# Input projection of the later groups as half-height matmuls over two PSUM banks, with the PE waits and the two SiLU reads that go with it

A Trainium2 kernel in raw Bass, reviewed for correctness before it was run.

## The reference

~~~python
import numpy as np
import jax
import jax.numpy as jnp
def _softmax(x, axis=-1):
    return jax.nn.softmax(x, axis=axis)
def _gelu(x):
    return jax.nn.gelu(x, approximate=True)
def _silu(x):
    return jax.nn.silu(x)
def _sigmoid(x):
    return jax.nn.sigmoid(x)
def _layernorm(x, axis=-1, eps=1e-05):
    m = jnp.mean(x, axis=axis, keepdims=True)
    v = jnp.var(x, axis=axis, keepdims=True)
    return (x - m) / jnp.sqrt(v + eps)
def _scatter_add(tgt, idx, src, axis=0):
    return tgt.at[idx].add(src)
def _segment_sum(src, seg, n):
    return jax.ops.segment_sum(src, seg, n)
kernel_name = 'mk_conv_attn_hybrid_d2_conv_nchw256_r4_436eb7'
def setup_inputs(seed: int=0):
    np.random.seed(seed)
    _w = jnp.asarray
    def _rec_inputs():
        import jax
        import jax.numpy as jnp
        _gk = jax.random.key(seed)
        x = -0.0003929 + 0.9999 * jax.random.normal(jax.random.fold_in(_gk, 1), (16, 64, 16, 16), jnp.float32)
        return x
    x = _rec_inputs()
    def _L0_conv_setup():
        import jax, jax.numpy as jnp
        import numpy as np
        B, D, LP, P = (16, 64, 16, 16)
        N = 64
        F = LP * P
        HID = 128
        NODE_SLICES = {'A': (0, 32), 'B': (32, 48), 'C': (48, 64)}
        EDGE_TYPES = [('A', 'B'), ('B', 'A'), ('A', 'C'), ('C', 'A'), ('B', 'C'), ('C', 'B'), ('A', 'A'), ('B', 'B'), ('C', 'C')]
        E = len(EDGE_TYPES)
        ks = jax.random.split(jax.random.key(seed), 8)
        s = lambda fan: 1.0 / np.sqrt(fan)
        return {'x': jax.random.normal(ks[0], (B, D, LP, P), jnp.float32), 'W1': jax.random.normal(ks[1], (D, N), jnp.float32) * s(D), 'b1': jnp.zeros((N,), jnp.float32), 'Wl': jax.random.normal(ks[2], (E, F, HID), jnp.float32) * s(F), 'bl': jnp.zeros((E, HID), jnp.float32), 'Wr': jax.random.normal(ks[3], (E, F, HID), jnp.float32) * s(F), 'Wf': jax.random.normal(ks[4], (HID, F), jnp.float32) * s(HID), 'bf': jnp.zeros((F,), jnp.float32), 'W2': jax.random.normal(ks[5], (N, D), jnp.float32) * s(N), 'b2': jnp.zeros((D,), jnp.float32), 'period': P}
    _L0_conv_all = _L0_conv_setup()
    _L0_conv_in = {k: v for k, v in _L0_conv_all.items() if k in ('W1', 'b1', 'Wl', 'bl', 'Wr', 'Wf', 'bf', 'W2', 'b2')}
    del _L0_conv_all
    def _L1_attn_setup():
        import jax, jax.numpy as jnp
        import numpy as np
        B, T, D = (4, 1024, 64)
        EXPAND, D_STATE = (2, 16)
        INNER = D * EXPAND
        key = jax.random.key(seed)
        ks = jax.random.split(key, 8)
        s = 0.02
        return {'x': jax.random.normal(ks[0], (B, T, D), jnp.float32), 'W_in': jax.random.normal(ks[1], (D, 2 * INNER), jnp.float32) * s, 'b_in': jnp.zeros((2 * INNER,), jnp.float32), 'W_conv': jax.random.normal(ks[2], (INNER, INNER), jnp.float32) * s, 'b_conv': jnp.zeros((INNER,), jnp.float32), 'A_log': jax.random.normal(ks[3], (INNER, D_STATE), jnp.float32) * 0.01, 'W_bc': jax.random.normal(ks[4], (INNER, 2 * D_STATE), jnp.float32) * s, 'b_bc': jnp.zeros((2 * D_STATE,), jnp.float32), 'W_dt': jax.random.normal(ks[5], (INNER, INNER), jnp.float32) * s, 'b_dt': jnp.zeros((INNER,), jnp.float32), 'W_out': jax.random.normal(ks[6], (INNER, D), jnp.float32) * s, 'b_out': jnp.zeros((D,), jnp.float32)}
    _L1_attn_all = _L1_attn_setup()
    _L1_attn_in = {k: v for k, v in _L1_attn_all.items() if k in ('W_in', 'b_in', 'W_conv', 'b_conv', 'A_log', 'W_bc', 'b_bc', 'W_dt', 'b_dt', 'W_out', 'b_out')}
    del _L1_attn_all
    def _L1_ffn_setup():
        import jax, jax.numpy as jnp
        import numpy as np
        TOP_K = 2
        LN_EPS = 1e-05
        key = jax.random.key(seed)
        ks = jax.random.split(key, 8)
        B, S, D, E, H = (16, 256, 64, 8, 256)
        x = jax.random.normal(ks[0], (B, S, D), dtype=jnp.float32)
        Wr = jax.random.normal(ks[1], (D, E), dtype=jnp.float32) * 0.1
        br = jnp.zeros((E,), dtype=jnp.float32)
        ln_g = jnp.ones((E, D), dtype=jnp.float32)
        ln_b = jnp.zeros((E, D), dtype=jnp.float32)
        W1 = jax.random.normal(ks[2], (E, D, H), dtype=jnp.float32) * (1.0 / np.sqrt(D))
        b1 = jnp.zeros((E, H), dtype=jnp.float32)
        W2 = jax.random.normal(ks[3], (E, H, D), dtype=jnp.float32) * (1.0 / np.sqrt(H))
        b2 = jnp.zeros((E, D), dtype=jnp.float32)
        return {'x': x, 'Wr': Wr, 'br': br, 'ln_g': ln_g, 'ln_b': ln_b, 'W1': W1, 'b1': b1, 'W2': W2, 'b2': b2}
    _L1_ffn_all = _L1_ffn_setup()
    _L1_ffn_in = {k: v for k, v in _L1_ffn_all.items() if k in ('Wr', 'br', 'ln_g', 'ln_b', 'W1', 'b1', 'W2', 'b2')}
    del _L1_ffn_all
    return {'x': x, 'L0_conv_W1': _L0_conv_in['W1'], 'L0_conv_b1': _L0_conv_in['b1'], 'L0_conv_Wl': _L0_conv_in['Wl'], 'L0_conv_bl': _L0_conv_in['bl'], 'L0_conv_Wr': _L0_conv_in['Wr'], 'L0_conv_Wf': _L0_conv_in['Wf'], 'L0_conv_bf': _L0_conv_in['bf'], 'L0_conv_W2': _L0_conv_in['W2'], 'L0_conv_b2': _L0_conv_in['b2'], 'L1_attn_W_in': _L1_attn_in['W_in'], 'L1_attn_b_in': _L1_attn_in['b_in'], 'L1_attn_W_conv': _L1_attn_in['W_conv'], 'L1_attn_b_conv': _L1_attn_in['b_conv'], 'L1_attn_A_log': _L1_attn_in['A_log'], 'L1_attn_W_bc': _L1_attn_in['W_bc'], 'L1_attn_b_bc': _L1_attn_in['b_bc'], 'L1_attn_W_dt': _L1_attn_in['W_dt'], 'L1_attn_b_dt': _L1_attn_in['b_dt'], 'L1_attn_W_out': _L1_attn_in['W_out'], 'L1_attn_b_out': _L1_attn_in['b_out'], 'L1_ffn_Wr': _L1_ffn_in['Wr'], 'L1_ffn_br': _L1_ffn_in['br'], 'L1_ffn_ln_g': _L1_ffn_in['ln_g'], 'L1_ffn_ln_b': _L1_ffn_in['ln_b'], 'L1_ffn_W1': _L1_ffn_in['W1'], 'L1_ffn_b1': _L1_ffn_in['b1'], 'L1_ffn_W2': _L1_ffn_in['W2'], 'L1_ffn_b2': _L1_ffn_in['b2']}
def reference(x, L0_conv_W1, L0_conv_b1, L0_conv_Wl, L0_conv_bl, L0_conv_Wr, L0_conv_Wf, L0_conv_bf, L0_conv_W2, L0_conv_b2, L1_attn_W_in, L1_attn_b_in, L1_attn_W_conv, L1_attn_b_conv, L1_attn_A_log, L1_attn_W_bc, L1_attn_b_bc, L1_attn_W_dt, L1_attn_b_dt, L1_attn_W_out, L1_attn_b_out, L1_ffn_Wr, L1_ffn_br, L1_ffn_ln_g, L1_ffn_ln_b, L1_ffn_W1, L1_ffn_b1, L1_ffn_W2, L1_ffn_b2):
    import jax
    import jax.numpy as jnp
    def _L0_conv_ref(x, W1, b1, Wl, bl, Wr, Wf, bf, W2, b2, period):
        import jax, jax.numpy as jnp
        import numpy as np
        B, D, LP, P = (16, 64, 16, 16)
        N = 64
        F = LP * P
        HID = 128
        NODE_SLICES = {'A': (0, 32), 'B': (32, 48), 'C': (48, 64)}
        EDGE_TYPES = [('A', 'B'), ('B', 'A'), ('A', 'C'), ('C', 'A'), ('B', 'C'), ('C', 'B'), ('A', 'A'), ('B', 'B'), ('C', 'C')]
        E = len(EDGE_TYPES)
        b = x.shape[0]
        h = jnp.einsum('bdlp,dn->bnlp', x, W1) + b1[None, :, None, None]
        hf = h.reshape(b, N, -1)
        xt = {t: hf[:, lo:hi] for t, (lo, hi) in NODE_SLICES.items()}
        mu = {t: v.mean(axis=1) for t, v in xt.items()}
        contribs = {t: [] for t in NODE_SLICES}
        for i, (s_t, d_t) in enumerate(EDGE_TYPES):
            c = (mu[s_t] @ Wl[i] + bl[i])[:, None, :] + jnp.einsum('bnf,fh->bnh', xt[d_t], Wr[i])
            contribs[d_t].append(c)
        outs = []
        for t in ('A', 'B', 'C'):
            o = jnp.mean(jnp.stack(contribs[t]), axis=0)
            o = jax.nn.relu(o) @ Wf + bf
            outs.append(o)
        out = jnp.concatenate(outs, axis=1)
        out = out.reshape(b, N, -1, period)
        y = jnp.einsum('bnlp,nd->bdlp', out, W2) + b2[None, :, None, None]
        return y
    def _L1_attn_ref(x, W_in, b_in, W_conv, b_conv, A_log, W_bc, b_bc, W_dt, b_dt, W_out, b_out):
        import jax, jax.numpy as jnp
        import numpy as np
        B, T, D = (4, 1024, 64)
        EXPAND, D_STATE = (2, 16)
        INNER = D * EXPAND
        x_proj = x @ W_in + b_in
        x_main, x_gate = jnp.split(x_proj, 2, axis=-1)
        x_conv = jax.nn.silu(x_main @ W_conv + b_conv)
        A = -jnp.exp(A_log)
        x_bc = x_conv @ W_bc + b_bc
        B_proj, C_proj = jnp.split(x_bc, 2, axis=-1)
        dt = jax.nn.softplus(x_conv @ W_dt + b_dt)
        def scan_step(h, inputs):
            x_t, dt_t, B_t, C_t = inputs
            A_bar = jnp.exp(dt_t[..., None] * A)
            B_bar = dt_t[..., None] * B_t[:, None, :]
            h_new = A_bar * h + B_bar * x_t[..., None]
            y_t = (h_new * C_t[:, None, :]).sum(axis=-1)
            return (h_new, y_t)
        tm = lambda a: jnp.swapaxes(a, 0, 1)
        h0 = jnp.zeros((x.shape[0], INNER, D_STATE), x_conv.dtype)
        _, y_seq = jax.lax.scan(scan_step, h0, (tm(x_conv), tm(dt), tm(B_proj), tm(C_proj)))
        y = jnp.swapaxes(y_seq, 0, 1)
        y = y * jax.nn.silu(x_gate)
        return y @ W_out + b_out
    def _L1_ffn_ref(x, Wr, br, ln_g, ln_b, W1, b1, W2, b2):
        import jax, jax.numpy as jnp
        import numpy as np
        TOP_K = 2
        LN_EPS = 1e-05
        B, S, D = x.shape
        N = B * S
        xt = x.reshape(N, D)
        logits = xt @ Wr + br
        probs = jax.nn.softmax(logits, axis=-1)
        top_p, top_idx = jax.lax.top_k(probs, TOP_K)
        weights = top_p / top_p.sum(axis=-1, keepdims=True)
        mu = xt.mean(axis=-1, keepdims=True)
        var = ((xt - mu) ** 2).mean(axis=-1, keepdims=True)
        xn = (xt - mu) * jax.lax.rsqrt(var + LN_EPS)
        xe = xn[None, :, :] * ln_g[:, None, :] + ln_b[:, None, :]
        h = jax.nn.gelu(jnp.einsum('end,edh->enh', xe, W1) + b1[:, None, :], approximate=False)
        y = jnp.einsum('enh,ehd->end', h, W2) + b2[:, None, :]
        y_tok = jnp.transpose(y, (1, 0, 2))
        sel = jnp.take_along_axis(y_tok, top_idx[:, :, None], axis=1)
        out = (weights[:, :, None] * sel).sum(axis=1)
        return out.reshape(B, S, D)
    def _gn(v, G=32, eps=1e-05):
        B_, C_, H_, W_ = v.shape
        g = v.reshape(B_, G, C_ // G, H_, W_)
        m = jnp.mean(g, axis=(2, 3, 4), keepdims=True)
        s = jnp.var(g, axis=(2, 3, 4), keepdims=True)
        return ((g - m) / jnp.sqrt(s + eps)).reshape(v.shape)
    def _ln_c(v, eps=1e-06):
        m = jnp.mean(v, axis=1, keepdims=True)
        s = jnp.var(v, axis=1, keepdims=True)
        return (v - m) / jnp.sqrt(s + eps)
    def _ln_t(v, eps=1e-05):
        m = jnp.mean(v, axis=-1, keepdims=True)
        s = jnp.var(v, axis=-1, keepdims=True)
        return (v - m) / jnp.sqrt(s + eps)
    def _to_tokens(v):
        B_, C_, H_, W_ = v.shape
        return v.reshape(B_, C_, H_ * W_).transpose(0, 2, 1)
    def _from_tokens(t, like):
        B_, C_, H_, W_ = like.shape
        return t.transpose(0, 2, 1).reshape(B_, C_, H_, W_)
    x = x + _L0_conv_ref(_gn(x), L0_conv_W1, L0_conv_b1, L0_conv_Wl, L0_conv_bl, L0_conv_Wr, L0_conv_Wf, L0_conv_bf, L0_conv_W2, L0_conv_b2, 16)
    t = _to_tokens(x)
    t = t + _L1_attn_ref(_ln_t(t), L1_attn_W_in, L1_attn_b_in, L1_attn_W_conv, L1_attn_b_conv, L1_attn_A_log, L1_attn_W_bc, L1_attn_b_bc, L1_attn_W_dt, L1_attn_b_dt, L1_attn_W_out, L1_attn_b_out)
    t = t + _L1_ffn_ref(_ln_t(t), L1_ffn_Wr, L1_ffn_br, L1_ffn_ln_g, L1_ffn_ln_b, L1_ffn_W1, L1_ffn_b1, L1_ffn_W2, L1_ffn_b2)
    x = _from_tokens(t, x)
    return x
_drawn_inputs = setup_inputs
def setup_inputs(seed=0):
    import zlib
    import numpy as np
    out = dict(_drawn_inputs(seed))
    spreads = {'L0_conv_b1': (0.0, 0.1),
     'L0_conv_bl': (0.0, 0.1),
     'L0_conv_bf': (0.0, 0.1),
     'L0_conv_b2': (0.0, 0.1),
     'L1_attn_b_in': (0.0, 0.8),
     'L1_attn_b_conv': (0.0, 0.8),
     'L1_attn_b_bc': (0.0, 0.8),
     'L1_attn_b_dt': (0.0, 0.8),
     'L1_attn_b_out': (0.0, 2.0),
     'L1_ffn_br': (0.0, 2.0),
     'L1_ffn_ln_g': (1.0, 0.6),
     'L1_ffn_ln_b': (0.0, 0.8),
     'L1_ffn_b1': (0.0, 2.0),
     'L1_ffn_b2': (0.0, 2.0)}
    factors = {'L1_attn_W_in': 8.0,
     'L1_attn_W_conv': 8.0,
     'L1_attn_A_log': 8.0,
     'L1_attn_W_bc': 8.0,
     'L1_attn_W_dt': 8.0,
     'L1_attn_W_out': 8.0,
     'L1_ffn_Wr': 8.0,
     'L1_ffn_W1': 8.0,
     'L1_ffn_W2': 8.0}
    for name, (base, spread) in spreads.items():
        noise = np.random.default_rng([zlib.crc32(name.encode()), seed]).standard_normal(out[name].shape)
        drawn = base * np.exp(spread * noise) if base else spread * noise
        out[name] = jnp.asarray(drawn.astype(out[name].dtype))
    for name, factor in factors.items():
        out[name] = (out[name] * factor).astype(out[name].dtype)
    return out
~~~

## The kernel before

This version passed the check below.

Parts that the change does not touch are left out, as marked.

~~~python
import concourse.bass as bass
from concourse import mybir
from contextlib import ExitStack
B, D, HW = 16, 64, 256
HALF = B // 2
G = HALF
T = 2 * HW
HID, NODES, NE = 128, 64, 9
NODE = {"A": (0, 32), "B": (32, 48), "C": (48, 64)}
EDGES = [("A", "B"), ("B", "A"), ("A", "C"), ("C", "A"), ("B", "C"), ("C", "B"), ("A", "A"), ("B", "B"), ("C", "C")]
INNER, ST = 128, 16
BLK = INNER // ST
NBLK = INNER // BLK
SLOTS = NBLK // 2
CHUNKS = 4
BY_PE = (8, 9, 10, 11, 12, 13, 14, 15)
EXP, FH = 8, 256
KC = FH // 128
NROWS = EXP * KC + NE + 2 + 1 + 1 + 1 + EXP + 1 + EXP + EXP
EPS = 1e-5
R, _at = {}, 0
for _name, _n in (("b1", EXP * KC), ("bl", NE), ("b_in", 2), ("b_conv", 1), ("b_dt", 1),
# ... lines 23 to 26 left out
SEMS = """ld_x0 ld_x1 ld_rows ld_wgn ld_wr ld_wl ld_wf ld_wssm ld_ffn ld_dup
# ... lines 28 to 41 left out
def build(nc, x, cW1, cb1, Wl, bl, Wr, Wf, bf, cW2, cb2, W_in, b_in, W_conv, b_conv, A_log, W_bc, b_bc,
          W_dt, b_dt, W_out, b_out, fWr, fbr, ln_g, ln_b, W1, b1, W2, b2, out):
    fp32, f32r = mybir.dt.float32, mybir.dt.float32r
    ALU = mybir.AluOpType
    ACT = mybir.ActivationFunctionType
    AX = mybir.AxisListType.X
    dt_dram = nc.dram_tensor("dt_scratch", (2, BLK, NBLK, T), fp32, kind="Internal").ap()
    u_dram = nc.dram_tensor("u_scratch", (2, BLK, NBLK, T), fp32, kind="Internal").ap()
    ctx = ExitStack()
    with ctx:
        def sb(name, shape, dt=fp32):
            return ctx.enter_context(nc.sbuf_tensor(name, shape, dt))
        S = {n: ctx.enter_context(nc.semaphore(n)) for n in SEMS}
# ... lines 55 to 119 left out
        RING = 8
# ... lines 121 to 139 left out
            for d in shape:
                n *= d
            names = "abcd"[:len(shape)]
            view = buf[:, at:at + n]
            if len(shape) > 1:
                view = view.rearrange("p (" + " ".join(names) + ") -> p " + " ".join(names), **dict(zip(names[1:], shape[1:])))
            return view, at + n
        gn = hs[:, :, :, :].rearrange("p a b t -> p (a b t)")[:, 0:HALF * HW].rearrange("p (b f) -> p b f", b=HALF)
        buf0 = av[:, :, :].rearrange("p m t -> p (m t)")
        buf1 = ub[:, :, :].rearrange("p m t -> p (m t)")
        sel0 = hs[:, RING - 1, :, :].rearrange("p a t -> p (a t)")[:, 0:4 * 128].rearrange("p (m n) -> p m n", m=4)
        B0 = hs[:, RING - 2, 0, :]
        W1g = wbs[:, :, :]
        W1r = hb[:, :, :].rearrange("p r t -> p (r t)").rearrange("p (e f) -> p e f", e=EXP)
        Wrs_raw, at = within(buf0, 0, [NE, 2, HID])
        Wls, at = within(buf0, at, [NE, 2, HID])
        hT, at = within(buf0, at, [2, B, NODES])
        Wrsum, at = within(buf1, 0, [3, 2, HID])
        rT, at = within(buf1, at, [B, NODES])
        selWf, at = within(buf1[0:32], at, [EXP, 2, 64])
        Wfs, at = within(buf1, at, [HW])
        bfs, at = within(buf1, at, [HW])
        Wcv, at = within(buf1, at, [INNER])
        Asel, at = within(buf1, at, [ST, BLK])
        cb1s, at = within(buf1, at, [NODES])
        cW1bd, at = within(buf1, at, [2 * NODES])
        rows, at = within(buf1[0:NROWS], at, [128])
        assert at <= NBLK * T
        P = ctx.enter_context(nc.psum_tensor("P", [128, 8, 512], fp32))
        BB = 2
        XD, XA, XB, XC, YS = 3, 4, 5, 6, 7
        v = nc.vector
        a_ = nc.scalar
        pe = nc.tensor
        gp = nc.gpsimd
        chances = P[:, XC, 64:64 + 4 * EXP].rearrange("p (c e) -> p c e", e=EXP)
        def gbank(g):
            return XC if g < 2 else XB
        def node_edges(t):
            return [i for i, (_, d) in enumerate(EDGES) if d == t]
        xv = x.rearrange("(h b) d l w -> h d b (l w)", h=2)
        ov = out.rearrange("(h b) d l w -> h d b (l w)", h=2)
        block = ctx.enter_context(nc.Block())
        def step_out(eng, g, p):
            eng.wait_ge(S["dt"], g + 1)
            eng.dma_start(dt_dram[p].rearrange("e j t -> j e t"), dts[:, p, :]).then_inc(S["dt_out"], 16)
            eng.wait_ge(S["u"], g + 1)
            eng.dma_start(u_dram[p].rearrange("e j t -> j e t"), u[:, :]).then_inc(S["u_out"], 16)
        def loads(c, g):
            return 16 * (g if c == 0 else g + 1)
        def sp_spread(sp_, g, p):
            since(sp_, "dt_in1", 16 * (g - 1))
            since(sp_, "u_in3", 16 * (g - 1))
            if g != 1:
                step_out(sp_, g, p)
            if g == 0:
                sp_.wait_ge(S["res_ready"], 4)
            for c in range(CHUNKS):
                since(sp_, "scan", SLOTS * (g - 1) + 2 * c + 2)
                if g == 0 and c == 0:
                    continue
                if c == (g == 0):
                    sp_.wait_ge(S["dt_out"], 16 * (g + 1))
                if 4 * c not in BY_PE:
                    sp_.dma_start(av[:, 4 * c:4 * c + 4, :], rep(dt_dram[p][:, 4 * c:4 * c + 4, :], 0, ST)).then_inc(S[f"dt_in{c}"], 16)
                if c == (g == 0):
                    sp_.wait_ge(S["u_out"], 16 * (g + 1))
                sp_.dma_start(ub[:, 4 * c:4 * c + 4, :], rep(u_dram[p][:, 4 * c:4 * c + 4, :], 0, ST)).then_inc(S[f"u_in{c}"], 16)
        def sp_out(sp_, g, p):
            sp_.wait_ge(S["acc"], EXP * (g + 1))
            for h in range(2):
                sp_.dma_start(ov[h, :, g:g + 1, :], acc[64 * h:64 * h + 64, p:p + 1, :]).then_inc(S["out_sem"], 16)
        @block.sync
        def _(sp_):
# ... lines 214 to 230 left out
            row("bl", bl)
            sp_.dma_start(rows[R["b_in"]:R["b_in"] + 1, :], b_in[0:INNER].unsqueeze(0)).then_inc(S["ld_rows"], 16)
            sp_.dma_start(rows[R["b_in"] + 1:R["b_in"] + 2, :].rearrange("p (q c e) -> p q c e", q=4, c=4),
                          b_in[INNER:2 * INNER].rearrange("(c q e) -> q c e", c=4, q=4).unsqueeze(0)).then_inc(S["ld_rows"], 16)
            row("b_conv", b_conv.unsqueeze(0))
            row("b_dt", b_dt.unsqueeze(0))
# ... lines 237 to 258 left out
        def step_input(eng, by, g, p):
            eng.wait_ge(S["sp_ln"], g + 1)
            eng.wait_ge(S["sp_relu"], g + 1)
            since(eng, "dt_out", 16 * (g - 1))
            since(eng, "dlo", g - 1)
            by.tensor_tensor(dts[:, p, :], rl[:, :], sp[:, :], ALU.add).then_inc(S["dt"], 1)
            eng.wait_ge(S["dt"], g + 1)
            by.tensor_tensor(u[:, :], dts[:, p, :], xc[:, p, :], ALU.mult).then_inc(S["u"], 1)
        def pool_restart(eng, g, c):
            if 4 * c not in BY_PE:
                since(eng, f"dt_in{c}", loads(c, g))
            gp.memset(av[:, 4 * c:4 * c + 4, :].rearrange("p m (h f) -> p m h f", h=2)[:, :, :, 0:1], 0.0).then_inc(S["col0"], 1)
        def pool_slot(eng, g, p, n):
            eng.wait_ge(S["scan"], SLOTS * g + n + 1)
            if n == 0:
                eng.wait_ge(S["cs"], g + 1)
            at = (SLOTS * g + n) % RING
            gp.tensor_tensor(hs[:, at, :, :], hs[:, at, :, :],
# ... lines 277 to 311 left out
        def _(eng):
# ... lines 313 to 320 left out
            gp.memset(selS[:, :, :], 0.0).then_inc(S["k_zero"], 1)
            gp.memset(Wzs[:, :, :], 0.0).then_inc(S["k_zero"], 1)
            gp.memset(Wgs[:, :, :], 0.0).then_inc(S["k_zero"], 1)
            eng.wait_ge(S["k_zero"], 10)
            for h in range(2):
# ... lines 326 to 332 left out
            gp.affine_select(out=gsel[:, :], in_=gsel[:, :], compare_op=ALU.is_ge, fill=0.0, base=0,
                             pattern=[[-BLK, NBLK]], channel_multiplier=1).then_inc(S["k_sel"], 1)
            gp.affine_select(out=selWf[:, :, :, :], in_=selWf[:, :, :, :], compare_op=ALU.not_equal, fill=1.0, base=0,
                             pattern=[[-1, EXP], [-2 * EXP, 2], [0, 64]], channel_multiplier=1).then_inc(S["k_sel"], 1)
# ... lines 337 to 339 left out
            gp.affine_select(out=gsel[:, :], in_=gsel[:, :], compare_op=ALU.is_ge, fill=0.0, base=BLK - 1,
                             pattern=[[BLK, NBLK]], channel_multiplier=-1).then_inc(S["k_sel"], 1)
            gp.affine_select(out=selWf[:, :, :, :], in_=selWf[:, :, :, :], compare_op=ALU.not_equal, fill=1.0, base=-EXP,
                             pattern=[[-1, EXP], [-2 * EXP, 2], [0, 64]], channel_multiplier=1).then_inc(S["k_sel"], 1)
# ... lines 344 to 374 left out
            pool_dlo(eng, 0)
            def body(i, p, nxt, nxt2, prev):
                q = 1 - p
                def weighted(lo):
# ... lines 379 to 399 left out
                    eng.wait_ge(S["cm"], SLOTS * i + 6)
                    if prev is not None:
                        eng.wait_ge(S["acc"], EXP * prev + 4)
                    pool_dlo(eng, nxt)
                    eng.wait_ge(S["dlo"], nxt + 1)
                pool_slot(eng, i, p, 6)
                if nxt is not None and i > 0:
                    pool_restart(eng, nxt, 0)
                    pool_restart(eng, nxt, 1)
                weighted(4)
                if nxt is not None:
                    pool_slot(eng, i, p, 7)
                if nxt is not None and i == 0:
                    pool_restart(eng, nxt, 0)
                    pool_restart(eng, nxt, 1)
                weighted(6)
            for i in range(G):
                body(i, i % 2, i + 1 if i + 1 < G else None, i + 2 if i + 2 < G else None, i - 1 if i > 0 else None)
            pool_router(eng, G - 1)
            for e in range(EXP):
                pool_acc(eng, G - 1, 1, e)
        def act_lnA1(eng, g, bank=XD):
            eng.wait_ge(S["cen1"], g + 1)
            since(eng, "var1", g)
            a_.activation(sq[:, :], P[:, bank, 0:HW], ACT.Square).then_inc(S["sq1"], 1)
        def act_lnA2(eng, g, bank=XD):
            eng.wait_ge(S["var1"], g + 1)
            since(eng, "xn1", g)
            a_.activation(rs[:, :], P[:, bank, HW:T], ACT.Ln, bias=epst[:, 0:1]).then_inc(S["ln1"], 1)
            eng.wait_ge(S["ln1"], g + 1)
            a_.activation(rs[:, :], rs[:, :], ACT.Exp, scale=-0.5).then_inc(S["rs1"], 1)
        def act_siluz(eng, g):
            eng.wait_ge(S["z_mm"], g + 1)
            since(eng, "c_rep_mm", g - 1)
            since(eng, "b_mm", g - 1)
            since(eng, "u", g - 1)
            a_.activation(xc[:, g % 2, :], P[:, XA, :], ACT.Silu, bias=bz[:, 0:1]).then_inc(S["xc"], 1)
        def act_silug(eng, g):
            eng.wait_ge(S["g_mm"], g + 1)
            since(eng, "yg", g - 2)
            a_.activation(sg[:, g % 3, :], P[:, gbank(g), :], ACT.Silu, bias=cols[:, R["b_in"] + 1:R["b_in"] + 2]).then_inc(S["sg"], 1)
        def act_abs(eng, g):
            eng.wait_ge(S["dtz_mm"], g + 1)
            since(eng, "dt", g)
            a_.activation(sp[:, :], P[:, XA, :], ACT.Abs, bias=cols[:, R["b_dt"]:R["b_dt"] + 1]).then_inc(S["sp_abs"], 1)
        def act_softplus(eng, g):
            eng.wait_ge(S["sp_abs"], g + 1)
            a_.activation(sp[:, :], sp[:, :], ACT.Exp, scale=-1.0).then_inc(S["sp_exp"], 1)
            eng.wait_ge(S["sp_exp"], g + 1)
            a_.activation(sp[:, :], sp[:, :], ACT.Ln, bias=onet[:, 0:1]).then_inc(S["sp_ln"], 1)
        def act_c(eng, g, p, bank=XC):
            eng.wait_ge(S["c_rep_mm"], g + 1)
            since(eng, "cm", SLOTS * (g - 1))
            a_.activation(Cs[:, p, :], P[:, bank, :], ACT.Identity, bias=bbcol[:, 1:2]).then_inc(S["cs"], 1)
        def act_dhi(eng, g):
            eng.wait_ge(S["dt"], g + 1)
            since(eng, "dt_pe", len(BY_PE) * g)
            a_.activation(D2[64:128, :], dts[64:128, g % 2, :], ACT.Copy).then_inc(S["dhi"], 1)
        def act_decay(eng, g, *blocks):
            for m in blocks:
                steps = av[:, m, :].rearrange("p (h f) -> p h f", h=2)[:, :, 1:HW]
                if m in BY_PE:
                    eng.wait_ge(S["dt_pe"], len(BY_PE) * g + BY_PE.index(m) + 1)
                    since(eng, "scan", SLOTS * (g - 1) + m // 2 + 1)
                    dt_of = P[:, (YS, XA)[m % 2], :].rearrange("p (h f) -> p h f", h=2)[:, :, 1:HW]
                elif g == 0 and m < 4:
                    eng.wait_ge(S["pdt"], m + 1)
                    dt_of = P[:, (YS, XB)[m % 2], :].rearrange("p (h f) -> p h f", h=2)[:, :, 1:HW]
                else:
                    if m % 4 == 0:
                        eng.wait_ge(S[f"dt_in{m // 4}"], loads(m // 4, g))
                    dt_of = steps
                a_.activation(steps, dt_of, ACT.Exp, scale=Aneg[:, m:m + 1]).then_inc(S["aexp"], 1)
        def act_lnF1(eng, g):
            eng.wait_ge(S["cen2"], g + 1)
            since(eng, "var2", g)
            a_.activation(sq2[:, :], P[:, XB, 0:HW], ACT.Square).then_inc(S["sq2"], 1)
        def act_rs2(eng, g):
            a_.activation(rs2[:, :], P[:, XB, HW:T], ACT.Ln, bias=epst[:, 0:1]).then_inc(S["ln2"], 1)
        def act_rq(eng, g):
            a_.activation(rqs[:, :], P[:, XB, HW:T], ACT.Ln, scale=1.0 + EPS, bias=eps2t[:, 0:1]).then_inc(S["lnq"], 1)
        def act_rs2_exp(eng, g):
            eng.wait_ge(S["ln2"], g + 1)
# ... lines 483 to 513 left out
        def act_gelu(eng, g, p):
            for r in (2 * p, 2 * p + 1):
                eng.wait_ge(S["f1"], EXP * KC * g + r + 1)
                since(eng, "f2", EXP * KC * g + max(r - 3, 0))
                a_.activation(hb[:, r % 4, :], P[:, (XA, XB)[r % 2], :], ACT.Gelu, bias=b1c[:, r:r + 1]).then_inc(S["gl"], 1)
        @block.scalar
        def _(eng):
# ... lines 521 to 526 left out
            eng.wait_ge(S["gn_var"], 1)
            a_.activation(gvar[:, :], P[:, 0, 2 * HALF:3 * HALF], ACT.Ln, bias=epst[:, 0:1]).then_inc(S["gn_ln"], 1)
            eng.wait_ge(S["gn_ln"], 1)
            a_.activation(grs[:, :], gvar[:, :], ACT.Exp, scale=-0.5).then_inc(S["gn_rs"], 1)
            eng.wait_ge(S["prep1"], 4)
            eng.wait_ge(S["wmt_ev"], 2)
            a_.activation(Aexp[:, :], P[:, 7, 192:192 + NBLK], ACT.Exp).then_inc(S["a_exp"], 1)
            eng.wait_ge(S["r_add"], 3)
            for b in (0, HALF // 2):
# ... lines 536 to 538 left out
            a_.activation(W1H[:, :, :], W1g[:, :, :], ACT.Copy).then_inc(S["ffn_h"], 1)
            def body(i, p, nxt, nxt2, prev):
                q = 1 - p
                act_decay(eng, i, *((4, 5, 6, 7) if i > 0 else (6, 7)))
# ... lines 543 to 592 left out
            eng.wait_ge(S["b_mm"], 1)
            a_.activation(B0, P[:, BB, :], ACT.Identity, bias=bbcol[:, 0:1]).then_inc(S["b0"], 1)
            act_lnA1(eng, 1)
            act_decay(eng, 0, 0, 1)
# ... lines 597 to 621 left out
        MIXED = (XA, XB, 0, 1)
        def dve_slot(eng, g, n):
# ... lines 624 to 636 left out
            eng.wait_ge(S["bm"], SLOTS * g + n + 1)
            eng.wait_ge(S["aexp"], NBLK * g + 2 * n + 2)
            if n % 2 == 0:
                eng.wait_ge(S["col0"], 2 if 2 * n in BY_PE else 2 * g + c + 3)
            since(eng, "ysum", 4 * g + n // 2 + 1 - RING // 2)
            v.tensor_tensor_scan(hs[:, (SLOTS * g + n) % RING].rearrange("p a t -> p (a t)"), av[:, 2 * n:2 * n + 2, :].rearrange("p a t -> p (a t)"),
# ... lines 643 to 715 left out
        def dve_expert(eng, g, e):
            if e % 2 == 0:
                eng.wait_ge(S["f2"], EXP * KC * g + 2 * KC * (e // 2 + 1))
                eng.wait_ge(S["wb"], EXP // 2 * g + e // 2 + 1)
            since(eng, "acc", EXP * g + max(e - 3, 0))
# ... lines 721 to 724 left out
        def _(eng):
# ... lines 726 to 771 left out
            v.tensor_copy(bbcol[:, :], P[:, 7, 208:210]).then_inc(S["bbcol"], 1)
            v.tensor_copy(cols[:, :], P[:, 7, 0:NROWS]).then_inc(S["cols_ev"], 1)
            for h in range(2):
                v.tensor_copy(WmT2[:, h, :], P[:, 7, 128:192]).then_inc(S["wmt_ev"], 1)
            eng.wait_ge(S["cols_ev"], 1)
            for ti, t in enumerate("ABC"):
                e0, e1, e2 = (R["bl"] + i for i in node_edges(t))
                v.tensor_tensor(blsum[:, ti:ti + 1], cols[:, e0:e0 + 1], cols[:, e1:e1 + 1], ALU.add).then_inc(S["bls_ready"], 1)
            eng.wait_ge(S["bls_ready"], 3)
            for ti, t in enumerate("ABC"):
                e2 = R["bl"] + node_edges(t)[2]
                v.tensor_tensor(blsum[:, ti:ti + 1], blsum[:, ti:ti + 1], cols[:, e2:e2 + 1], ALU.add).then_inc(S["bls_ready"], 1)
            eng.wait_ge(S["bls_ready"], 6)
            eng.wait_ge(S["prep2"], 2)
            eng.wait_ge(S["k_zero"], 10)
            for h in range(2):
                q = slice(64 * h, 64 * h + 64)
                v.tensor_copy(Wzs[q, h, :], P[q, 7, 0:128]).then_inc(S["wz"], 1)
                v.tensor_copy(Wgs[q, h, :].rearrange("p (q c e) -> p q c e", q=4, c=4),
                              Wins[q, INNER:2 * INNER].rearrange("p (c q e) -> p q c e", c=4, q=4)).then_inc(S["wz"], 1)
            v.tensor_tensor(bz[:, :], P[:, 7, 128:129], cols[:, R["b_conv"]:R["b_conv"] + 1], ALU.add).then_inc(S["bz"], 1)
            eng.wait_ge(S["a_exp"], 1)
            v.tensor_scalar(Aneg[:, :], Aexp[:, :], -1.0, None, ALU.mult).then_inc(S["a_neg"], 1)
# ... lines 795 to 832 left out
            residual(3)
            def body(i, p, nxt, nxt2, prev):
                q = 1 - p
                def experts(lo):
# ... lines 837 to 856 left out
                if i == 0:
                    eng.wait_ge(S["prep2"], 3)
                    v.tensor_tensor(b1c[:, :], P[:, XB, 0:EXP * KC], cols[:, R["b1"]:R["b1"] + EXP * KC], ALU.add).then_inc(S["b1c"], 1)
                dve_slot(eng, i, 3)
                dve_slot(eng, i, 4)
# ... lines 862 to 869 left out
                if nxt is None:
                    last = hs[:, (SLOTS * G - 1) % RING, :, :]
                    eng.wait_ge(S["cm"], SLOTS * G - 1)
                    eng.wait_ge(S["scan"], SLOTS * G)
                    v.tensor_tensor(last, last, rep(Cs[:, p, :], 1, 2), ALU.mult).then_inc(S["cm"], 1)
                experts(6)
            for i in range(G):
                body(i, i % 2, i + 1 if i + 1 < G else None, i + 2 if i + 2 < G else None, i - 1 if i > 0 else None)
            dve_gate(eng, G - 1)
            dve_t1(eng, G - 1, 1)
            dve_xn2(eng, G - 1, lambda: dve_lnF(eng, G - 1))
            eng.wait_ge(S["xh2"], 2 * G)
            v.tensor_tensor(X2[64:128, :], xnt2[:, :], X2[0:64, :], ALU.subtract).then_inc(S["xl2"], 1)
            dve_router1(eng, G - 1)
            dve_router2(eng, G - 1)
            for e in range(EXP):
                dve_expert(eng, G - 1, e)
        def pe_sum(eng, g, k):
            eng.wait_ge(S["cm"], SLOTS * g + 2 * k + 2)
            if k == 0:
                since(eng, "yg", g)
                eng.wait_ge(S["aexp"], NBLK * g + 15)
                since(eng, "wb", EXP // 2 * min(g, G - 1))
            for q in range(4):
                n = 2 * k + q // 2
                last = pe.matmul(P[32 * q:32 * q + 32, YS, :], selS[:, k, :], hs[:, (SLOTS * g + n) % RING, q % 2, :],
                                 start=(k == 0), stop=(k == 3))
            last.then_inc(S["ysum"], 1)
        def pe_cenA(eng, g, bank=XD):
            since(eng, "me", EXP * (g - 3))
            pe.matmul(P[:, bank, 0:HW], cen_m[:, :], res[:, slice(g * HW, g * HW + HW)], start=True, stop=True).then_inc(S["cen1"], 1)
        def pe_varA(eng, g, bank=XD):
            eng.wait_ge(S["sq1"], g + 1)
            pe.matmul(P[:, bank, HW:T], avg_m[:, :], sq[:, :], start=True, stop=True).then_inc(S["var1"], 1)
        def pe_projz(eng, g):
            eng.wait_ge(S["xn1"], g + 1)
            since(eng, "sp_relu", g)
            if g == 1:
                eng.wait_ge(S["cs"], 1)
            since(eng, "aexp", NBLK * (g - 1))
            since(eng, "gl", EXP * KC * (g - 2) - 1)
            for h in range(2):
                last = pe.matmul(P[:, XA, HW * h:HW * h + HW], Wzs[:, h, :], xnt[:, :], start=True, stop=True)
            last.then_inc(S["z_mm"], 1)
        def pe_projg(eng, g):
            if g < 2:
                since(eng, "cs", g)
                since(eng, "sg", g)
            since(eng, "gl", EXP * KC * (g - 2))
            for h in range(2):
                last = pe.matmul(P[:, gbank(g), HW * h:HW * h + HW], Wgs[:, h, :], xnt[:, :], start=True, stop=True)
            last.then_inc(S["g_mm"], 1)
        def pe_dtz(eng, g):
            eng.wait_ge(S["xc"], g + 1)
            pe.matmul(P[:, XA, :], Wdts[:, :], xc[:, g % 2, :], start=True, stop=True).then_inc(S["dtz_mm"], 1)
        def pe_b(eng, g):
            eng.wait_ge(S["xc"], g + 1)
            since(eng, "bm", SLOTS * g)
            pe.matmul(P[:, BB, :], Wrep[:, 0].rearrange("p s e -> p (s e)"), xc[:, g % 2, :], start=True, stop=True).then_inc(S["b_mm"], 1)
        def pe_c(eng, g, bank=XC):
            if bank == XC:
                eng.wait_ge(S["sg"], g + 1)
            else:
                eng.wait_ge(S["sp_relu"], g + 1)
            since(eng, "t1", g - 1)
            pe.matmul(P[:, bank, :], Wrep[:, 1].rearrange("p s e -> p (s e)"), xc[:, g % 2, :], start=True, stop=True).then_inc(S["c_rep_mm"], 1)
        def pe_po(eng, g):
            eng.wait_ge(S["yg"], g + 1)
            since(eng, "me", EXP * g)
            eng.wait_ge(S["sg"], so_far(g, 3))
            for h in range(2):
                last = pe.matmul(P[64 * h:64 * h + 64, XC, 0:HW], Wouts[:, :], ygs[:, HW * h:HW * h + HW], start=True, stop=True)
            last.then_inc(S["po"], 1)
        def pe_cenF(eng, g, p):
            eng.wait_ge(S["t1"], g + 1)
            since(eng, "gl", EXP * KC * g)
            pe.matmul(P[:, XB, 0:HW], cen_m[:, :], t1[:, p, :], start=True, stop=True).then_inc(S["cen2"], 1)
        def pe_varF(eng, g):
            eng.wait_ge(S["sq2"], g + 1)
            pe.matmul(P[:, XB, HW:T], avg_m[:, :], sq2[:, :], start=True, stop=True).then_inc(S["var2"], 1)
        def pe_spread(eng, g, m):
            eng.wait_ge(S["dlo"], g + 1)
            if m == 8:
                since(eng, "yg", g)
            elif m == 9:
                eng.wait_ge(S["sp_relu"], so_far(g, 2))
            else:
                eng.wait_ge(S["aexp"], NBLK * g + m - 1)
            pe.matmul(P[:, (YS, XA)[m % 2], :], selD[:, m - BY_PE[0], :], D2[:, :],
                      start=True, stop=True).then_inc(S["dt_pe"], 1)
        def pe_dt0(eng, m):
            if m >= 2:
                eng.wait_ge(S["aexp"], m - 1)
            pe.matmul(P[:, (YS, XB)[m % 2], :], sel0[:, m, :], dts[:, 0, :], start=True, stop=True).then_inc(S["pdt"], 1)
        def pe_u0(eng, m):
            pe.matmul(P[:, m % 2, :], sel0[:, m, :], u[:, :], start=True, stop=True).then_inc(S["pu"], 1)
        def pe_router(eng, g):
            eng.wait_ge(S["cs"], so_far(g, 3))
            pe.matmul(P[:, XC, 0:4 * EXP], ident[:, :], rep(brs[:, :], 1, 4), start=True, stop=False).then_inc(S["lgb"], 1)
            eng.wait_ge(S["tn"], g + 1)
            for q in range(2):
                pe.matmul(P[:, XC, 2 * EXP * q:2 * EXP * q + 2 * EXP], tns[:, 128 * q:128 * q + 128],
                          Wrt[:, :, :].rearrange("p h e -> p (h e)"), start=False, stop=(q == 1)).then_inc(S["lg"], 1)
        def pe_wt(eng, g):
            eng.wait_ge(S["vlo"], g + 1)
            eng.wait_ge(S["xn1"], so_far(g, 4))
            since(eng, "me", EXP * g)
            for q in range(2):
                pe.transpose(P[0:32, XD, 128 * q:128 * q + 128], vv[:, q].rearrange("p h r e -> p (h r e)"), ident[:, :]).then_inc(S["wtr"], 1)
        def pe_wb(eng, g, r):
# ... lines 980 to 983 left out
            for e in (2 * r, 2 * r + 1):
                pe.matmul(P[:, YS, HW * (e % 2):HW * (e % 2) + HW], selW[:, e, :], wT[:, :],
                          start=True, stop=True).then_inc(S["wb_mm"], 1)
        def pe_f1(eng, g, r):
            e, k = r // KC, r % KC
            if r == 0:
                eng.wait_ge(S["xl2"], g + 1)
                eng.wait_ge(S["sp_relu"], so_far(g, 2))
                eng.wait_ge(S["aexp"], NBLK * so_far(g, 2))
            if r >= 2:
                eng.wait_ge(S["gl"], EXP * KC * g + r - 1)
            bank = (XA, XB)[r % 2]
            pe.matmul(P[:, bank, :], W1H[:, e, 128 * k:128 * k + 128], X2[:, :], start=True, stop=False)
            pe.matmul(P[:, bank, :], W1L[:, e, 128 * k:128 * k + 128], X2[:, :], start=False, stop=True).then_inc(S["f1"], 1)
        def pe_f2(eng, g, r):
            e, k = r // KC, r % KC
            eng.wait_ge(S["gl"], EXP * KC * g + r + 1)
            pair = r // (2 * KC)
            if r == 0:
# ... lines 1003 to 1007 left out
            for h in range(2):
                last = pe.matmul(P[64 * h:64 * h + 64, (XC, XD)[pair % 2], HW * (e % 2):HW * (e % 2) + HW], W2s[:, e, k, :],
                                 hb[:, r % 4, HW * h:HW * h + HW], start=(k == 0), stop=(k == KC - 1))
            last.then_inc(S["f2"], 1)
        def pe_pair(eng, g, p):
            if p < EXP:
# ... lines 1014 to 1022 left out
        def _(eng):
            eng.wait_ge(S["k_sel"], 6)
            eng.wait_ge(S["gn_agg"], HALF)
            pe.matmul(P[:, 0, 0:HALF], pair_m[:, :], mv[:, :, 0], start=True, stop=True).then_inc(S["gn_avg"], 1)
            eng.wait_ge(S["gn_dsq"], 2)
            pe.matmul(P[:, 0, 2 * HALF:3 * HALF], pair_m[:, :], gdev[:, 1, :], start=True, stop=True).then_inc(S["gn_var"], 1)
            eng.wait_ge(S["ld_wgn"], 48)
            eng.wait_ge(S["gn_ln"], 1)
            def features(fh):
                for b in range(HALF):
# ... lines 1033 to 1036 left out
                    if b % 4 == 3:
                        last.then_inc(S["ht_mm"], 1)
            features(0)
            features(1)
# ... lines 1041 to 1045 left out
            eng.wait_ge(S["a_selx"], 1)
            pe.matmul(P[:, 7, 192:192 + NBLK], Asel[:, :, :].rearrange("p s e -> p (s e)"), gsel[:, :], start=True, stop=True).then_inc(S["prep1"], 1)
            eng.wait_ge(S["bbx"], 1)
            pe.transpose(P[:, 7, 208:210], bbx[:, :, :].rearrange("p s e -> p (s e)"), ident[0:2, 0:2]).then_inc(S["prep1"], 1)
            eng.wait_ge(S["wrs_ready"], 6)
            eng.wait_ge(S["ht_ev"], 4)
            for ti, t in enumerate("ABC"):
# ... lines 1053 to 1055 left out
                for fh in range(2):
                    last = pe.matmul(P[:, bank, at:at + B * n], Wrsum[:, ti, fh, :], hT[:, fh, :, lo:hi], start=(fh == 0), stop=(fh == 1))
                last.then_inc(S["o_mm"], 1)
            eng.wait_ge(S["wmt_ev"], 2)
            eng.wait_ge(S["a_exp"], 1)
            pe.matmul(P[:, 7, 0:128], WmT2[:, :, :].rearrange("p h d -> p (h d)"), Wcv[:, :], start=True, stop=True).then_inc(S["prep2"], 1)
            pe.matmul(P[:, 7, 128:129], Wcv[:, :], cols[:, R["b_in"]:R["b_in"] + 1], start=True, stop=True).then_inc(S["prep2"], 1)
            eng.wait_ge(S["ld_wl"], 32)
            eng.wait_ge(S["mu_ready"], 9)
            for ti, t in enumerate("ABC"):
                todo = [(i, fh) for i in node_edges(t) for fh in range(2)]
                for n, (i, fh) in enumerate(todo):
                    last = pe.matmul(P[:, 6, B * ti:B * ti + B], Wls[:, i, fh, :], mu[:, "ABC".index(EDGES[i][0]), fh, :],
                                     start=(n == 0), stop=(n == len(todo) - 1))
                last.then_inc(S["c_mm"], 1)
            eng.wait_ge(S["ld_wf"], 64)
            def outputs(c):
                eng.wait_ge(S["r_ready"], c // 2 + 1)
                for b in range(2 * c, 2 * c + 2):
                    for h in range(2):
                        last = pe.matmul(P[64 * h:64 * h + 64, c, HW * (b % 2):HW * (b % 2) + HW], rT[:, HALF * h + b, :], Wfs[:, :],
                                         start=True, stop=True)
                last.then_inc(S["out_mm"], 1)
            def mixed(c):
                eng.wait_ge(S["out_ev"], c + 1)
                pe.matmul(P[:, MIXED[c], :], cW2bd[:, :], gn[:, 2 * c:2 * c + 2, :].rearrange("p b f -> p (b f)"), start=True, stop=True).then_inc(S["y_mm"], 1)
            outputs(0)
            outputs(1)
            eng.wait_ge(S["c_ev"], 3)
            eng.wait_ge(S["r_add"], 3)
            eng.wait_ge(S["wz"], 4)
            eng.wait_ge(S["bz"], 1)
            mixed(0)
            outputs(2)
# ... lines 1090 to 1121 left out
            pe_dtz(eng, 1)
            eng.wait_ge(S["aexp"], 4)
            eng.wait_ge(S["ld_ffn"], 32)
            for e in range(EXP):
                for k in range(KC):
                    last = pe.matmul(P[:, XB, KC * e + k:KC * e + k + 1], W1r[0:64, e, 128 * k:128 * k + 128],
                                     cols[0:64, R["ln_b"] + e:R["ln_b"] + e + 1], start=True, stop=True)
            last.then_inc(S["prep2"], 1)
            eng.wait_ge(S["k_selu"], 4)
            eng.wait_ge(S["k_seld"], len(BY_PE))
            def body(i, p, nxt, nxt2, prev):
# ... lines 1133 to 1137 left out
                if prev is not None:
                    pe_cenF(eng, prev, q)
                pe_spread(eng, i, 10)
                if prev is not None:
                    eng.wait_ge(S["xn1"], so_far(prev, 3))
                    since(eng, "me", EXP * prev)
                    pe_warm(eng, 2, XD)
                    pe_varF(eng, prev)
                pe_spread(eng, i, 11)
                if nxt is not None:
                    pe_c(eng, nxt)
                pe_spread(eng, i, 12)
                if nxt2 is not None:
                    pe_cenA(eng, nxt2)
                if prev is not None:
                    pe_router(eng, prev)
                pe_spread(eng, i, 13)
                if nxt2 is not None:
                    pe_varA(eng, nxt2)
                pe_spread(eng, i, 14)
                pe_spread(eng, i, 15)
                if prev is not None:
                    eng.wait_ge(S["xl2"], prev + 1)
                    pe_warm(eng, 2, XB)
                    pe_pair(eng, prev, 0)
                    pe_f1(eng, prev, 2)
                    pe_f1(eng, prev, 3)
                    pe_wt(eng, prev)
                    pe_f2(eng, prev, 0)
                    pe_f2(eng, prev, 1)
                    for n in range(2, 6):
                        pe_pair(eng, prev, n)
                        pe_wb(eng, prev, n - 2)
                    for n in range(6, 8):
                        pe_pair(eng, prev, n)
                if nxt2 is not None:
                    pe_projz(eng, nxt2)
                    pe_projg(eng, nxt2)
                if prev is not None:
                    pe_pair(eng, prev, 8)
                if nxt is not None:
                    pe_b(eng, nxt)
                if nxt2 is not None:
                    pe_dtz(eng, nxt2)
                for k in range(4):
                    if k == 3 and nxt is None:
                        pe_warm(eng, 10, XB)
                    pe_sum(eng, i, k)
            for i in range(G):
                if i == 1:
                    eng.wait_ge(S["k_selw"], 1)
                    eng.wait_ge(S["ld_dup"], 64)
                    eng.wait_ge(S["ffn_l"], 1)
                    eng.wait_ge(S["b1c"], 1)
                body(i, i % 2, i + 1 if i + 1 < G else None, i + 2 if i + 2 < G else None, i - 1 if i > 0 else None)
            pe_po(eng, G - 1)
            pe_warm(eng, 2)
            pe_cenF(eng, G - 1, 1)
            pe_warm(eng, 4)
            pe_varF(eng, G - 1)
            pe_warm(eng, 6)
            pe_router(eng, G - 1)
            pe_warm(eng, 3)
            pe_pair(eng, G - 1, 0)
            pe_f1(eng, G - 1, 2)
            pe_f1(eng, G - 1, 3)
            pe_wt(eng, G - 1)
            pe_f2(eng, G - 1, 0)
            pe_f2(eng, G - 1, 1)
            for n in range(2, 6):
                pe_pair(eng, G - 1, n)
                pe_wb(eng, G - 1, n - 2)
            for n in range(6, 9):
                pe_pair(eng, G - 1, n)
_INS = [('x', 'x'), ('L0_conv_W1', 'cW1'), ('L0_conv_b1', 'cb1'), ('L0_conv_Wl', 'Wl'), ('L0_conv_bl', 'bl'),
# ... lines 1213 to 1218 left out
def kernel(**inputs):
# ... lines 1220 to 1225 left out
    for name, short in _INS:
        a = _np.ascontiguousarray(inputs[name])
        arrays[f"in_{name}"] = a
        args[short] = nc.dram_tensor(f"in_{name}", a.shape, _mybir.dt.from_np(a.dtype), kind="ExternalInput").ap()
    args["out"] = nc.dram_tensor("out_0", (B, D, 16, 16), _mybir.dt.float32, kind="ExternalOutput").ap()
# ... lines 1231 to 1234 left out
~~~

## The change

For groups 2 and up, the z and gate projections no longer contract over 128 rows with zero-padded weights. Each half of the batch pair uses only its own 64 rows of `Wzs`, `Wgs` and `xnt`, so the two halves can sit in different row groups of the PE array and write different banks, XA and XB. z takes columns `0:HW` and the gate takes `HW:T` of both banks, and each SiLU reads its result with one access across the two banks. The first two groups keep the old layout in XA and XC.

~~~diff
--- before.py
+++ after.py
@@ -172,10 +172,8 @@
         a_ = nc.scalar
         pe = nc.tensor
         gp = nc.gpsimd
         chances = P[:, XC, 64:64 + 4 * EXP].rearrange("p (c e) -> p c e", e=EXP)
-        def gbank(g):
-            return XC if g < 2 else XB
         def node_edges(t):
             return [i for i, (_, d) in enumerate(EDGES) if d == t]
         xv = x.rearrange("(h b) d l w -> h d b (l w)", h=2)
         ov = out.rearrange("(h b) d l w -> h d b (l w)", h=2)
@@ -432,13 +430,20 @@
             eng.wait_ge(S["z_mm"], g + 1)
             since(eng, "c_rep_mm", g - 1)
             since(eng, "b_mm", g - 1)
             since(eng, "u", g - 1)
-            a_.activation(xc[:, g % 2, :], P[:, XA, :], ACT.Silu, bias=bz[:, 0:1]).then_inc(S["xc"], 1)
+            if g < 2:
+                a_.activation(xc[:, g % 2, :], P[:, XA, :], ACT.Silu, bias=bz[:, 0:1]).then_inc(S["xc"], 1)
+            else:
+                eng.wait_ge(S["g_mm"], g + 1)
+                a_.activation(xc[:, g % 2, :].rearrange("p (h f) -> p h f", h=2), P[:, XA:XB + 1, 0:HW], ACT.Silu, bias=bz[:, 0:1]).then_inc(S["xc"], 1)
         def act_silug(eng, g):
             eng.wait_ge(S["g_mm"], g + 1)
             since(eng, "yg", g - 2)
-            a_.activation(sg[:, g % 3, :], P[:, gbank(g), :], ACT.Silu, bias=cols[:, R["b_in"] + 1:R["b_in"] + 2]).then_inc(S["sg"], 1)
+            if g < 2:
+                a_.activation(sg[:, g % 3, :], P[:, XC, :], ACT.Silu, bias=cols[:, R["b_in"] + 1:R["b_in"] + 2]).then_inc(S["sg"], 1)
+            else:
+                a_.activation(sg[:, g % 3, :].rearrange("p (h f) -> p h f", h=2), P[:, XA:XB + 1, HW:T], ACT.Silu, bias=cols[:, R["b_in"] + 1:R["b_in"] + 2]).then_inc(S["sg"], 1)
         def act_abs(eng, g):
             eng.wait_ge(S["dtz_mm"], g + 1)
             since(eng, "dt", g)
             a_.activation(sp[:, :], P[:, XA, :], ACT.Abs, bias=cols[:, R["b_dt"]:R["b_dt"] + 1]).then_inc(S["sp_abs"], 1)
@@ -910,18 +915,30 @@
             since(eng, "gl", EXP * KC * (g - 2) - 1)
             for h in range(2):
                 last = pe.matmul(P[:, XA, HW * h:HW * h + HW], Wzs[:, h, :], xnt[:, :], start=True, stop=True)
             last.then_inc(S["z_mm"], 1)
+        def pe_proj(eng, g):
+            eng.wait_ge(S["xn1"], g + 1)
+            eng.wait_ge(S["sp_relu"], g)
+            eng.wait_ge(S["aexp"], NBLK * (g - 1))
+            since(eng, "gl", EXP * KC * (g - 1))
+            eng.wait_ge(S["b1c"], 1)
+            for h in range(2):
+                last = pe.matmul(P[:, (XA, XB)[h], 0:HW], Wzs[64 * h:64 * h + 64, h, :], xnt[64 * h:64 * h + 64, :], start=True, stop=True)
+            last.then_inc(S["z_mm"], 1)
+            for h in range(2):
+                last = pe.matmul(P[:, (XA, XB)[h], HW:T], Wgs[64 * h:64 * h + 64, h, :], xnt[64 * h:64 * h + 64, :], start=True, stop=True)
+            last.then_inc(S["g_mm"], 1)
         def pe_projg(eng, g):
-            if g < 2:
-                since(eng, "cs", g)
-                since(eng, "sg", g)
-            since(eng, "gl", EXP * KC * (g - 2))
-            for h in range(2):
-                last = pe.matmul(P[:, gbank(g), HW * h:HW * h + HW], Wgs[:, h, :], xnt[:, :], start=True, stop=True)
+            since(eng, "cs", g)
+            since(eng, "sg", g)
+            for h in range(2):
+                last = pe.matmul(P[:, XC, HW * h:HW * h + HW], Wgs[:, h, :], xnt[:, :], start=True, stop=True)
             last.then_inc(S["g_mm"], 1)
         def pe_dtz(eng, g):
             eng.wait_ge(S["xc"], g + 1)
+            if g >= 2:
+                eng.wait_ge(S["sg"], g + 1)
             pe.matmul(P[:, XA, :], Wdts[:, :], xc[:, g % 2, :], start=True, stop=True).then_inc(S["dtz_mm"], 1)
         def pe_b(eng, g):
             eng.wait_ge(S["xc"], g + 1)
             since(eng, "bm", SLOTS * g)
@@ -1170,10 +1187,9 @@
                         pe_wb(eng, prev, n - 2)
                     for n in range(6, 8):
                         pe_pair(eng, prev, n)
                 if nxt2 is not None:
-                    pe_projz(eng, nxt2)
-                    pe_projg(eng, nxt2)
+                    pe_proj(eng, nxt2)
                 if prev is not None:
                     pe_pair(eng, prev, 8)
                 if nxt is not None:
                     pe_b(eng, nxt)
~~~

## The check

The check is the build for the chip, then a run in the instruction-level simulator with its race detector on. The run must end, and the outputs must be finite and agree with the reference within bounds. The ways it can end:

A. it passes
B. a data race: two accesses to the same memory (SBUF, PSUM or DRAM) that nothing orders, a PSUM bank conflict among them
C. a semaphore race: a wait that different increments can meet, or an increment or clear that is not ordered with a wait and can change what the wait sees
D. deadlock or hang: instructions wait on each other for ever, whether the build finds the cycle, the simulator stops, or the run times out
E. NaN or inf turns up in an output or on the way
F. wrong values: finite, but they differ from the reference by more than the check allows
G. a read of memory that was never written or still holds another tile's data, or an access out of bounds
H. the build refuses the kernel: no space, an operand or instruction that the hardware rules do not allow, or a check of the builder such as low-precision accumulation
I. the chip stops the program with an error

## The review, before the run

**Waits at the head of `pe_proj` (least trusted).** The routine runs in PE `body(i)` with g = i + 2. The expert work done in that body belongs to `prev` = i - 1 = g - 3. `act_gelu` raises `gl` once per r, 16 per group, after `eng.wait_ge(S["f1"], EXP * KC * g + r + 1)`. Once group k is finished, `gl` is 16(k + 1). By the time PE reaches `pe_proj(eng, nxt2)`, pairs 0 to 7 of `prev` have been issued, so `gl` can reach at most 16(g - 2).

The old code waited for `EXP * KC * (g - 2)` before writing XB and one less before writing XA. The new line is `since(eng, "gl", EXP * KC * (g - 1))`, one whole group more.

- Body 0, g = 2: the wait is `gl >= 16`. `prev` is None, so no `pe_f1` of any group has been issued and `gl` is 0. `pe_f1` of group 0 comes in body 1, later in the same in-order PE stream.
- Those matmuls also need `xl2 >= 1`. That follows from t1 of group 0 and so from `pe_sum(eng, 0, k)`, which stands after `pe_proj` in body 0.
- Body 1, g = 3, would wait for 32 with only 16 reachable.

The definition of `since` is not shown. Calls such as `since(eng, "dt_out", 16 * (g - 1))` at g = 0 fix its meaning: wait when the count is positive. With 16 it is a real wait. PE waits for ACT's gelu, ACT waits for `f1`, and `f1` is behind PE's own wait. No other visible instruction raises `gl`.

**Other waits in `pe_proj`.** `aexp >= 16(g - 1)` covers the decays of group i, which read dt copies from XA; the old code had the same count. `sp_relu >= g` covers the earlier use of XA through group g - 1. `b1c >= 1` protects the DVE read of `P[:, XB, 0:EXP * KC]`; its producer `prep2` is in the PE prologue, so it is reachable.

**Banks XA and XB after the projection.** `act_siluz` waits for `g_mm >= g + 1` as well as `z_mm`, so PE has finished both banks when ACT reads `P[:, XA:XB + 1, 0:HW]`. `pe_dtz` overwrites all of XA and now waits for `sg >= g + 1`, which closes the gate read of XA. This needs ACT to run `act_silug` before `act_abs`; that part of the ACT body is not shown, and the opposite order would be a second cycle. XB is next written by cenF in the following body, and `pe_po` waits for `sg` at `so_far(g, 3)`.

**PSUM flags.** Per the Trainium skill's PSUM page, a starting matmul clears written-bits across the bank but not the data. The gate matmul into `HW:T` therefore leaves z in `0:HW` intact, and nothing accumulates there.

**Row groups.** Within `pe_proj`, XA only takes rows 0:64 and XB only rows 64:128, so its own concurrent row tiles never share a bank. Weights and moving data start at the same partition.

**Values and shapes.** `Wzs[q, h, :]` and `Wgs[q, h, :]` hold the nonzero half for each h, so the 64-row product equals the padded one. The ACT output view `(h f)` gives [128, 2, 256], matching the two-bank read. The destinations keep the h-major order that later readers expect.

**Ring reuse.** `xc` (two deep) and `sg` (three deep) keep their waits on `c_rep_mm`, `b_mm`, `u` and `yg`.

**Groups 0 and 1.** `pe_projg` keeps XC with the `cs` and `sg` waits. Its dropped `gl` wait had a non-positive count there.

Everything but the `gl` count closes. That count cannot be met on the first trip of the main loop.

A 2%, B 1%, C 0.5%, D 95%, E 0.2%, F 0.5%, G 0.3%, H 0.4%, I 0.1%

Forecast: D

## The result

The version deadlocked.

~~~text
DeadlockException: Deadlock detected!
simulate(): machine quiescent with 5 timeline(s) still parked — deadlock:
  core 0 I-1019: parked on SemWait { wait: SyncWait { sync_type: semaphore, id: 168, ant_name: Some("z_mm"), wait_mode: sem_ge_imm, wait_value: Some(3), wait_reg: None }, receive_overhead_ns: 4 }
  core 0 I-118: parked on SemWait { wait: SyncWait { sync_type: semaphore, id: 180, ant_name: Some("dt"), wait_mode: sem_ge_imm, wait_value: Some(3), wait_reg: None }, receive_overhead_ns: 0 }
  core 0 I-2236: parked on SemWait { wait: SyncWait { sync_type: semaphore, id: 173, ant_name: Some("b_mm"), wait_mode: sem_ge_imm, wait_value: Some(2), wait_reg: None }, receive_overhead_ns: 11 }
  core 0 I-3403: parked on SemWait { wait: SyncWait { sync_type: semaphore, id: 239, ant_name: Some("gl"), wait_mode: sem_ge_imm, wait_value: Some(16), wait_reg: None }, receive_overhead_ns: 12 }
  core 0 I-358: parked on SemWait { wait: SyncWait { sync_type: semaphore, id: 196, ant_name: Some("scan"), wait_mode: sem_ge_imm, wait_value: Some(9), wait_reg: None }, receive_overhead_ns: 8 }
  Core 0: PE waits for ACT, ACT waits for PE.
  Core 0: PE is stuck at I-3403 (EventSemaphore, just before kernel.py:926): gl (Sem239) is 0 and must be >= 16. ACT I-1090 (Activation, kernel.py:523) would add 1, but comes 47 instructions after I-1019, where ACT is stuck; 127 more instructions would add to it.
  Core 0: ACT is stuck at I-1019 (EventSemaphore, just before kernel.py:438): z_mm (Sem168) is 2 and must be >= 3. PE I-3405 (Matmult, kernel.py:926) would add 1, but comes 2 instructions after I-3403, where PE is stuck; 5 more instructions would add to it.
  Core 0: DVE is stuck at I-2236 (EventSemaphore, just before kernel.py:640): b_mm (Sem173) is 1 and must be >= 2. PE I-3410 (Matmult, kernel.py:945) would add 1, but comes 6 instructions after I-3403, where PE is stuck; 6 more instructions would add to it.
  Core 0: PL is stuck at I-358 (EventSemaphore, just before kernel.py:274): scan (Sem196) is 8 and must be >= 9. DVE I-2242 (TensorScalarPtr, kernel.py:647) would add 1, but comes 4 instructions after I-2236, where DVE is stuck; 55 more instructions would add to it.
  Core 0: SP is stuck at I-118 (DMACopy, kernel.py:183): dt (Sem180) is 2 and must be >= 3. PL I-364 (TensorTensor, kernel.py:262) would add 1, but comes 4 instructions after I-358, where PL is stuck; 5 more instructions would add to it.
~~~

## The repair

A later version passed the same check. Against the failing version:

~~~diff
--- before.py
+++ after.py
@@ -914,19 +914,19 @@
             since(eng, "aexp", NBLK * (g - 1))
             since(eng, "gl", EXP * KC * (g - 2) - 1)
             for h in range(2):
                 last = pe.matmul(P[:, XA, HW * h:HW * h + HW], Wzs[:, h, :], xnt[:, :], start=True, stop=True)
             last.then_inc(S["z_mm"], 1)
         def pe_proj(eng, g):
             eng.wait_ge(S["xn1"], g + 1)
             eng.wait_ge(S["sp_relu"], g)
             eng.wait_ge(S["aexp"], NBLK * (g - 1))
-            since(eng, "gl", EXP * KC * (g - 1))
+            since(eng, "gl", EXP * KC * (g - 2))
             eng.wait_ge(S["b1c"], 1)
             for h in range(2):
                 last = pe.matmul(P[:, (XA, XB)[h], 0:HW], Wzs[64 * h:64 * h + 64, h, :], xnt[64 * h:64 * h + 64, :], start=True, stop=True)
             last.then_inc(S["z_mm"], 1)
             for h in range(2):
                 last = pe.matmul(P[:, (XA, XB)[h], HW:T], Wgs[64 * h:64 * h + 64, h, :], xnt[64 * h:64 * h + 64, :], start=True, stop=True)
             last.then_inc(S["g_mm"], 1)
         def pe_projg(eng, g):
             since(eng, "cs", g)
~~~

## Why

The fault is one count in the new `pe_proj`: `since(eng, "gl", EXP * KC * (g - 1))`. `EXP * KC` is 16, and `act_gelu` raises `gl` once for each r, so 16 times per group.

`body(i)` on PE calls `pe_proj(eng, nxt2)`, so g = i + 2. The expert work in that body belongs to `prev` = i - 1 = g - 3. When groups 0 to g - 3 are finished, `gl` is 16(g - 2). The wait asks for one group more than that.

The first trip shows it. In body 0, g is 2 and the count is 16 * (2 - 1) = 16. There `prev` is None, so no `pe_f1` has been issued and `gl` is 0. The message agrees: "gl (Sem239) is 0 and must be >= 16".

The places in code order are these:

- **PE.** Inside `pe_proj` for g = 2 the `gl` wait (I-3403) comes first. The z matmul that raises `z_mm` (I-3405) comes two instructions later.
- **ACT.** `z_mm` must be >= 3, which is `eng.wait_ge(S["z_mm"], g + 1)` in `act_siluz` with g = 2 (I-1019). The first gelu that would raise `gl` (I-1090) comes 47 instructions later.

PE therefore waits for a gelu that lies behind ACT's wait, and ACT waits for a matmul that lies behind PE's wait. That is the reported cycle.

A second obstacle stands in the code. `act_gelu` waits for `f1`, and `pe_f1` of group 0 is issued in body 1, after `pe_proj` of body 0 in the same PE stream. A different ACT order would not have made 16 reachable at that point.

The other three engines only follow:

- DVE needs `b_mm` 2. PE raises it in `pe_b(eng, nxt)`, which stands after `pe_proj` in body 0.
- Pool needs `scan` 9, which is `SLOTS * g + n + 1` with g = 1 and n = 0. DVE would give it.
- SP needs `dt` 3, which Pool's `step_input` would give.

The repair changes one line, to `since(eng, "gl", EXP * KC * (g - 2))`. At g = 2 the count is 0, and `gl` is already there. At g = 3 it is 16, which group 0's experts supply. The earlier version waited for the same count in `pe_projg`, just after the z matmuls of `pe_projz`, and passed.

This is a cure and not a silencing, because the ordering that the matmuls need is kept. The last gelu readers of XA and XB before `pe_proj(g)` belong to group g - 3, and `gl` = 16(g - 2) covers all of them. The next group's `pe_f1` writes come later in PE order. The old XA wait was one lower, `EXP * KC * (g - 2) - 1`, because it guarded only XA. The new routine writes XB in its first loop as well, so it needs the full count.

The half-height matmuls, the two-bank SiLU reads, the extra `g_mm` wait in `act_siluz`, the `sg` wait in `pe_dtz` and the `b1c` wait are all unchanged in the passing version. They have nothing to do with the deadlock.

The definition of `since` is not printed. Its effect with a positive count is settled by the message, which shows a wait for 16. Whether a count of 0 emits no wait or one that is met at once is not shown, and either gives the same result.

## On a chip

A chip would most likely hang here too, since PE and ACT would each hold an in-order stream at a wait whose increment lies behind the other's wait. This rests on the code and on the Trainium skill's "Debugging Trainium Hangs" page, which names an unsatisfiable set of semaphore waits as a cause of hangs; not run on a chip.

## The review in hindsight

The review was right in letter and in place. The deciding step was to set the index of the call against the index of the work done so far: g = i + 2 for the projection, g - 3 for the finished experts. It then put in the first trip: "Body 0, g = 2: the wait is `gl >= 16`." The comparison with the two counts of the old code confirmed that the new one was a group too high.

There is one small gap. The review wrote "PE waits for ACT's gelu, ACT waits for `f1`, and `f1` is behind PE's own wait." That dependence is real, but ACT never got as far as a gelu. It parked earlier, at `eng.wait_ge(S["z_mm"], g + 1)` in `act_siluz`, which is fed by the z matmul directly behind the stuck wait. Following what PE would have produced next inside `pe_proj` itself gives that shorter cycle.

The reading of `since` from its call sites held for a positive count. The other areas that the review closed stayed unchanged in the passing version.

## What to carry to other kernels

When two routines are merged or a wait is rewritten in a software-pipelined loop, work out each count for the first trip and compare it with the increments that instructions earlier in every involved stream can have produced. Write down which group the call handles and which group's work is finished there; a count one group too high can make the wait unreachable, and one too low can leave a hazard unguarded. If the old code had a count for the same hazard at the same place, explain any difference. Check that a guard covers every earlier user of the bank that nothing else orders, and that it does not depend on work issued after it in its own stream.
